# A change to a kernel

A Trainium2 kernel in raw Bass. Each change is traced through the code before it is run; then its result is given, and at the end why.

## The inputs

From the reference program:

~~~python
kernel_name = 'mk_gnn_ffn_d1_gnn_r16_8a17b1'
~~~

The reference program's inputs, by name, type and shape:

~~~text
x: float32 [6250, 256]
src: int32 [100000]
dst: int32 [100000]
L0_gnn_W_in: float32 [256, 256]
L0_gnn_b_in: float32 [256]
L0_gnn_Wl: float32 [4, 256, 256]
L0_gnn_bl: float32 [4, 256]
L0_gnn_Wg: float32 [4, 256, 256]
L0_gnn_bg: float32 [4, 256]
L0_gnn_gamma: float32 [4, 256]
L0_gnn_beta: float32 [4, 256]
L0_ffn_Wr: float32 [256, 8]
L0_ffn_br: float32 [8]
L0_ffn_W1: float32 [8, 256, 512]
L0_ffn_b1: float32 [8, 512]
L0_ffn_W2: float32 [8, 512, 256]
L0_ffn_b2: float32 [8, 256]
L0_ffn_gamma: float32 [256]
L0_ffn_beta: float32 [256]
~~~

## The kernel

This version passes the check below. Parts that the changes do not touch are left out, as marked.

~~~python
import concourse.bass as bass
from concourse import mybir
from contextlib import ExitStack
F32 = mybir.dt.float32
F16 = mybir.dt.float16
BF16 = mybir.dt.bfloat16
F8 = mybir.dt.float8e4
I32 = mybir.dt.int32
I16 = mybir.dt.int16
U32 = mybir.dt.uint32
U16 = mybir.dt.uint16
U8 = mybir.dt.uint8
# ... lines 13 to 15 left out
ds = bass.ds
P = 128
N = 6250
NE = 100000
D = 256
KC = D // P
T = -(-N // P)
# ... lines 23 to 30 left out
PK = 5
LANES = 11
PARTS = -(-P // LANES)
WP = -(-T * LANES // 4) * 4
HALFP = WP // 2
FIELDS = -(-T // PK)
W = PK * P
HALF = W // 2
MG = 4
MLOOP = (T - 1) // (2 * MG)
XT = 2 * MG
PLANES = 3
# ... lines 43 to 48 stand in the diff
FC = FF // P
PADDST = (T + 1) * P - P // 2 + 8
EPS = 1e-5
SPAN = 30000.0
ROWNORM = 16.0
CAPACITY = float(-(-N * 5 // (4 * EX)))
DIV = -(-2048 // LANES)
CONSTS = 13
SUP = RING
GR = LOOP + 1
ZSCALE = 1024.0
TINY = 1e-15
# ... lines 61 to 63 left out
def hold(eng, sem, value):
    eng.wait_ge(sem, value)
    eng.nop(nofuse=True)
class Steps:
# ... lines 68 to 76 left out
    def hold(self):
        hold(self.eng, self.sem, self.base + self.k)
def build(nc, x, src, dst, W_in, b_in, Wl, bl, Wg, bg, gamma, beta, Wr, br, W1, b1, W2, b2, fgamma, fbeta, out):
    assert all(e * DIV >> 11 == e // LANES for e in range(P)) and 2 * PARTS <= 24 and 2 * PAIRS == T - 1
    assert RING * LOOP == T - 1 and 2 * MG * MLOOP == T - 1 and NB <= 2 * 512 and FIELDS <= 10
    A = nc.dram_tensor("adjacency", [T, P, T, P // 4], I32).ap()
    AG = nc.dram_tensor("adjacency_general", [FIELDS * PK, PLANES, P, T, P], BF16).ap()
    ctx = ExitStack()
    with ctx:
# ... lines 86 to 89 left out
        tab = sb("tab", [P, 2 * T, 2 * D], F16)
        tabf = tab[:, :, :].rearrange("p t f -> p (t f)").bitcast(F32)
        X = tabf[:, 0:T * D].rearrange("p (t f) -> p t f", f=D)
        H = tabf[:, T * D:].rearrange("p (t f) -> p t f", f=D)
        spare = tabf[:, T * D:]
        stage = [spare[:, h * T * P:(h + 1) * T * P].bitcast(F8).rearrange("p (t m s) -> p t m s", m=MG, s=P)
                 for h in range(2)]
        stage32 = [spare[:, h * T * P:(h + 1) * T * P].bitcast(I32).rearrange("p (t m s) -> p t m s", m=MG, s=P // 4)
# ... lines 98 to 114 left out
        before = scratch(T)
# ... lines 116 to 137 left out
        region = sb("region", [P, RW])
        at[0] = 0
        def work(*shape):
            words = 1
            for k in shape:
                words *= k
            return part(region, words, RW)
        hot_s = work(SLOTS * WP // 2).bitcast(BF16).rearrange("p (j s) -> p j s", s=WP)
        hot_a = work(WIN * P // 2).bitcast(F16).rearrange("p (s j) -> p s j", j=WIN)
        at[0] = 0
        ghot_s = work(WIN * W // 2).bitcast(BF16).rearrange("p (j s) -> p j s", s=W)
        ghot_d = work(WIN * P // 2).bitcast(F16).rearrange("p (s j) -> p s j", j=WIN)
        gwords = work(W).bitcast(I32)
        gmasked = work(PLANES * W).bitcast(I32).rearrange("p (k s) -> p k s", s=W)
# ... lines 152 to 166 left out
        at[0] = 0
        Abuf = work((RING + 1) * T * P // 4)
        A_s = Abuf.bitcast(F8).rearrange("p (a m s) -> p a m s", m=T, s=P)
        A32_s = Abuf.bitcast(I32).rearrange("p (a w) -> p a w", a=RING + 1)
        AG_s = Abuf.bitcast(BF16).rearrange("p (a m s) -> p a m s", m=T, s=P)
        U = work(RING * D).rearrange("p (a f) -> p a f", f=D)
        uT = work(D).bitcast(F16).rearrange("p (a k n) -> p a k n", k=KC, n=P)
        at[0] += (RING + 1) * D
        Wl_s = region[:, at[0]:at[0] + LAYERS * KC * D].rearrange("p (l k f) -> p l k f", l=LAYERS, k=KC)
        at[0] -= (RING + 1) * D
        gT = region[:, at[0]:at[0] + RING * SUPW].rearrange("p (b n) -> p b n", n=SUPW)
        gx = Abuf[:, 0:2 * TOP * FC * SUPW].bitcast(F16).rearrange("p (b a f n) -> p b a f n", b=2, a=2, n=SUPW)
        assert RING * SUPW <= (RING + 4) * D
        lo_f = work((RING + 1) * D).rearrange("p (a f) -> p a f", f=D)
        acc_s, hs, Q, Z, Zn, Zg, hf = (work(D) for _ in range(7))
        mean_s = work(D).rearrange("p (k n) -> p k n", k=KC)
        xb = work(RING * D).rearrange("p (a f) -> p a f", f=D)
        bg_s = region[:, (RING + 1) * T * P // 4:(RING + 1) * T * P // 4 + LAYERS * D].rearrange("p (l f) -> p l f", f=D)
        assert at[0] <= RW and LAYERS * D == (RING + 1) * D
        Wsq = U[:, 0:KC, :]
        xnb = sb("xnb", [P, D])
        xnT = sb("xnT", [P, KC, P])
        iota = sb("iota", [P, P], F16)
        rep = sb("rep", [P, P, WIN], F16)
        iota_w = sb("iota_w", [P, W], I16)
        ident = sb("ident", [P, P])
        mean_w = sb("mean_w", [P, P])
        mean_last = sb("mean_last", [P, P])
        ones = sb("ones", [P, P])
        one_b = sb("one_b", [P, 1], BF16)
        zero_b = sb("zero_b", [P, P], BF16)
        tile_base = sb("tile_base", [P, T])
# ... lines 199 to 227 left out
        bound = sb("bound", [P, LAYERS])
# ... lines 229 to 234 left out
        wbound = sb("wbound", [P, LAYERS])
# ... lines 236 to 263 left out
        bank = [ctx.enter_context(nc.psum_tensor(f"bank{i}", [P, 512], F32)) for i in range(8)]
        T3 = [bank[i][:, 0:D].rearrange("p (k n) -> p k n", k=KC) for i in range(8)]
        acc = [bank[0], bank[1], bank[2], bank[7]]
# ... lines 267 to 270 left out
        x_in = [sem(f"x_in{c}") for c in range(MLOOP)]
        const_set = sem("const_set")
        pool_step = sem("pool_step")
        dve_setup = sem("dve_setup")
# ... lines 275 to 307 left out
        xnT_done = sem("xnT_done")
        xnT_copied = sem("xnT_copied")
        in_mm = sem("in_mm")
        h0_ready = sem("h0_ready")
        h0_summed = sem("h0_summed")
        hi0_ready = sem("hi0_ready")
        tab_ready = sem("tab_ready")
        hsum_ready = sem("hsum_ready")
        dve_start = sem("dve_start")
        mean_done = sem("mean_done")
        mean_copied = sem("mean_copied")
        ctx_done = sem("ctx_done")
        a_in = [sem(f"a_in{a}") for a in range(RING + 1)]
        plane_in = sem("plane_in")
        plane_used = sem("plane_used")
        agg_done = sem("agg_done")
        lo_ready = sem("lo_ready")
        u_ready = sem("u_ready")
# ... lines 326 to 329 left out
        wmax_set = sem("wmax_set")
        wsum_done = sem("wsum_done")
        wscale_set = sem("wscale_set")
        whi_done = sem("whi_done")
        wx_ready = sem("wx_ready")
# ... lines 335 to 390 left out
        CE = 4
        CF = 8
        OUT_PER = [16 * (LOOP + 1), 16 * LOOP, 16 * LOOP]
        def spans(f):
            return f * PK, min(PK, T - f * PK)
        def tiles(eng, step, n0):
            step(n0, 0, 0, RING)
            with eng.Fori(0, LOOP) as i:
                for a in range(RING):
                    step(n0 + (i * RING + a + 1), i * RING + a + 1, i, a)
        def rows(t):
# ... lines 402 to 407 stand in the diff
                    step(i * RING + u, i, u, P)
            step(T - 1, LOOP, 0, LAST)
        def columns_all(step):
            step(0, 0, 0)
            for i in range(MLOOP):
                for k in range(1, 2 * MG + 1):
                    step(i * (2 * MG) + k, k, i)
        def every_word(eng, step):
            with eng.Fori(0, T) as m:
                with eng.Fori(0, FIELDS) as g:
                    step(m * FIELDS + g, m, g)
# ... lines 419 to 421 left out
        def layers(eng, one):
            one(0, 0, False)
            with eng.Fori(1, LAYERS - 1) as l:
                one(l, l * T, False)
            one(LAYERS - 1, (LAYERS - 1) * T, True)
        @block.sync
        def _(sp):
            full = (CH - 1) * P * P
            rest = (NE - full) // P
# ... lines 431 to 436 left out
            for raw, v in ((raw_dst, dst), (raw_src, src)):
                sp.dma_start(raw[:, 0:CH - 1, :], v[0:full].rearrange("(k r e) -> r k e", r=P, e=P)).then_inc(edges_in, 16)
                sp.dma_start(raw[0:rest, CH - 1, :],
                             v[full:full + rest * P].rearrange("(r e) -> r e", e=P)).then_inc(edges_in, 16)
                sp.dma_start(raw[rest:rest + 1, CH - 1, 0:NE - full - rest * P],
                             v[full + rest * P:NE].rearrange("(r e) -> r e", r=1)).then_inc(edges_in, 16)
# ... lines 443 to 446 left out
            for c in range(MLOOP):
                t, n = 1 + c * XT, XT if c < MLOOP - 1 else XT - 1
                sp.dma_start(X[:, t:t + n, :], x[t * P:(t + n) * P, :].rearrange("(t p) f -> p t f", p=P)).then_inc(x_in[c], 16)
            sp.dma_start(X[0:LAST, T - 1, :], x[(T - 1) * P:N, :]).then_inc(x_in[MLOOP - 1], 16)
# ... lines 451 to 456 left out
            def write(h, m0, width):
                sp.wait_ge(staged, m0 + width + 1)
                sp.dma_start(A[:, :, ds(m0, width), :].rearrange("t p m s -> p t (m s)"),
                             stage32[h][:, :, 0:width, :].rearrange("p t m s -> p t (m s)")).then_inc(a_written[h], 16)
            with sp.Fori(0, MLOOP) as i:
                for h in range(2):
                    write(h, i * (2 * MG) + h * MG, MG)
            write(0, T - 1, 1)
            sp.wait_ge(a_written[0], 16 * (MLOOP + 2))
            sp.wait_ge(a_written[1], 16 * (MLOOP + 1))
            def layer_weights():
                sp.dma_start(bg_s, bg.rearrange("(o l) f -> o l f", o=1).to_broadcast([P, LAYERS, D])).then_inc(wl_in, 16)
                sp.dma_start(Wl_s, Wl.rearrange("l (k p) f -> p l k f", p=P)).then_inc(wl_in, 16)
# ... lines 470 to 484 stand in the diff
                    for k in range(PLANES):
                        sp.dma_start(AG[ds(g * PK, PK), k, :, ds(m, 1), :].rearrange("t p m s -> p t (m s)"),
                                     gstage[:, k, :].rearrange("p (t s) -> p t s", s=P)).then_inc(g_written, 16)
                every_word(sp, planes)
                sp.wait_ge(g_written, 16 * PLANES * (T * FIELDS + 1))
                sp.wait_ge(g_deg, T * FIELDS + 2)
                layer_weights()
                with sp.Fori(0, LAYERS) as l:
                    with sp.Fori(0, T) as t:
                        with sp.Fori(0, PLANES) as k:
                            hold(sp, plane_used, (l * T + t) * PLANES + k + 1)
                            sp.dma_start(AG_s[:, 0, :, :].rearrange("p m s -> p (m s)"),
                                         AG[ds(t, 1), ds(k, 1), :, :, :].rearrange("o q p m s -> (o q p) (m s)")
# ... lines 498 to 505 left out
            for a in range(TOP):
                e = sp.value_load(topi[0:1, a:a + 1], min_val=0, max_val=EX - 1)
                chosen.append(e)
                sp.dma_start(W1_s[:, a * KC:(a + 1) * KC, :],
                             W1[ds(e, 1), :, :].rearrange("o (k p) f -> p (o k) f", p=P)).then_inc(w1_in[a], 16)
                sp.dma_start(b1_s[:, a, :], b1[ds(e, 1), :].rearrange("o (p c) -> (o p) c", c=FC)).then_inc(w1_in[a], 16)
            for a, e in enumerate(chosen):
                sp.dma_start(b2_s[:, a, :], b2[ds(e, 1), :].to_broadcast([P, D])).then_inc(b2_in, 16)
            for a, e in enumerate(chosen):
                sp.dma_start(W2_s[:, a, :, :], W2[ds(e, 1), :, :].rearrange("o (p c) f -> p (o c) f", c=FC)).then_inc(w2_in, 16)
            def store(t, i, u, r):
                sp.wait_ge(out_ready, t + SUP + 1)
                sp.dma_start(out[ds(t * P, r), :], xb[0:r, u, :]).then_inc(out_out[u], 16)
# ... lines 519 to 522 left out
        def _(pool):
# ... lines 524 to 538 left out
                           allow_small_or_imprecise_dtypes=True).then_inc(const_set, 1)
            nc.gpsimd.iota(iota_w[:], pattern=[[1, W]], base=0, channel_multiplier=0,
                           allow_small_or_imprecise_dtypes=True).then_inc(const_set, 1)
            nc.gpsimd.iota(tile_base[:], pattern=[[P, T]], base=0, channel_multiplier=0,
                           allow_small_or_imprecise_dtypes=True).then_inc(const_set, 1)
            nc.gpsimd.iota(group_base[:], pattern=[[W, FIELDS]], base=0, channel_multiplier=0,
                           allow_small_or_imprecise_dtypes=True).then_inc(const_set, 1)
            nc.gpsimd.memset(mean_w[:], 1.0 / N).then_inc(const_set, 1)
            nc.gpsimd.memset(ones[:], 1.0).then_inc(const_set, 1)
            nc.gpsimd.memset(ones_b[:], 1.0).then_inc(const_set, 1)
            nc.gpsimd.memset(one_b[:], 1.0).then_inc(const_set, 1)
            nc.gpsimd.memset(zero_b[:], 0.0).then_inc(const_set, 1)
            nc.gpsimd.memset(half_c[:], -0.5).then_inc(const_set, 1)
            nc.gpsimd.iota(rep[:], pattern=[[1, P], [0, WIN]], base=0, channel_multiplier=0,
                           allow_small_or_imprecise_dtypes=True).then_inc(const_set, 1)
            pool.wait_ge(tab_ready, T)
            def again(t, i, u, r):
                hold(pool, x1_ready, t + 1)
                nc.gpsimd.dma_start(xb[0:r, u, :], x[ds(t * P, r), :]).then_inc(x2_in[u], 16)
            tiles3(pool, again)
            def rsqrt(t):
                r = rows(t)
                hold(pool, fvar_ready, t + 1)
                nc.gpsimd.tensor_scalar(sd[0:r, :], mv[0:r, 1:2], EPS, 1.0, ALU.add, ALU.mult).then_inc(pool_ffn, 1)
                hold(pool, pool_ffn, t + 1)
                nc.gpsimd.tensor_tensor(rs[0:r, :], sd[0:r, :], half_c[0:r, :], ALU.pow).then_inc(frstd_ready, 1)
            for t in range(T):
                rsqrt(t)
        @block.vector
        def _(dve):
# ... lines 569 to 572 left out
            dve.sem_inc(u_ready, RING)
# ... lines 574 to 628 left out
            own.done(v.tensor_scalar(mean_last[:], mean_w[:], valid[:, T - 1:T], None, ALU.mult))
# ... lines 630 to 634 left out
            def relative(m):
                start = dve.value_load(starts[0:1, m:m + 1], min_val=0, max_val=COLS - WIN)
                v.tensor_scalar(drel[m % 2][:], dstf[:, ds(start, WIN)], tile_base[:, m:m + 1], None,
# ... lines 638 to 645 left out
            def hots(m, k, i):
# ... lines 647 to 653 left out
                for at, j in enumerate(slots):
                    if m > 1:
                        dve.wait_ge(hot_used, freed(m, j))
                    v.tensor_scalar(hot_s[:, j, :], iota_w[:, 0:WP], src_col[:, ds(first_block[0] + j, 1)],
                                    src_w[:, ds(first_block[0] + j, 1)], ALU.is_equal, ALU.mult).then_inc(hot_ready, 1)
                    if m == 0 and at == 0:
                        hot_rows(0)
                    if at == 1:
                        dve.wait_ge(x_in[i] if k else x0_in, 32 if k and i == MLOOP - 1 else 16)
                        x_own.done(v.bn_stats(xst[:], X[:, m, :]))
                    if at == 2:
                        x_own.hold()
# ... lines 666 to 698 left out
            own.done(v.scalar_tensor_tensor(out=bound[:, 1:LAYERS], in0=gmax[:, 0:LAYERS - 1], scalar=ROWNORM,
# ... lines 700 to 705 left out
            dve.wait_ge(deg_done, MG + 1 + T + 1)
# ... lines 707 to 711 left out
            def general():
                def word(n, m, g):
                    with dve.Fori(0, COLS // WIN) as i:
                        for j in range(WIN):
                            q = (n * (COLS // WIN) + i) * WIN + j
                            c = ds(i * WIN + j, 1)
                            dve.wait_ge(g_used, q + 1)
                            v.tensor_scalar(ghot_d[:, :, j], iota[:], tile_base[:, ds(m, 1)], dstf[:, c], ALU.add,
                                            ALU.is_equal)
                            v.tensor_scalar(ghot_s[:, j, :], iota_w[:], group_base[:, ds(g, 1)], srcf[:, c], ALU.add,
# ... lines 722 to 734 left out
            own.done(v.scalar_tensor_tensor(out=bound[:, 0:1], in0=nstd[:], scalar=ROWNORM, in1=nmax[:, 1:2],
                                            op0=ALU.mult, op1=ALU.add))
            own.wait()
            own.done(v.tensor_scalar(bound[:], bound[:], 1e-30, 1.0 / SPAN, ALU.max, ALU.mult))
            own.wait()
            own.done(v.reciprocal(upscale[:], bound[:]))
# ... lines 741 to 756 left out
            def low(n, to, h, at, made):
                dve.wait_ge(made, n + 1)
                v.scalar_tensor_tensor(out=tab[:, to, D:2 * D], in0=h, scalar=c_write[:, ds(at, 1)],
                                       in1=tab[:, to, 0:D], op0=ALU.mult, op1=ALU.subtract).then_inc(tab_ready, 1)
            def add_rows(t, h):
                return v.scalar_tensor_tensor(out=hsum[:], in0=h, scalar=valid[:, ds(t, 1)], in1=hsum[:],
# ... lines 763 to 765 left out
            with dve.Fori(0, T // SEVEN) as i:
                for k in range(SEVEN):
                    first_low(i * SEVEN + k)
            dve.wait_ge(h0_summed, 1)
            own.done(v.tensor_copy(hsum[:], bank[5][:, D:2 * D]))
            own.wait()
            dve.wait_ge(tab_ready, T)
# ... lines 773 to 779 left out
            v.scalar_tensor_tensor(out=wbound[:], in0=wmax[:, LAYERS:], scalar=-1.0, in1=wmax[:, 0:LAYERS],
                                   op0=ALU.mult, op1=ALU.max).then_inc(wmax_set, 1)
            dve.wait_ge(wsum_done, 1)
            own.done(v.tensor_scalar(wbound[:], bank[6][:, 0:LAYERS], 1e-30, 1.0 / SPAN, ALU.max, ALU.mult))
            own.wait()
            v.reciprocal(wscale[:], wbound[:]).then_inc(wscale_set, 1)
            own.done(v.tensor_tensor(wmax[:, 0:LAYERS], wbound[:], bound[:], ALU.mult))
# ... lines 787 to 794 left out
            dve.sem_inc(wx_ready, 1)
# ... lines 796 to 800 left out
            def moments(t):
                end_own.at(t * CE)
                hold(dve, x1_ready, t + RING + 1)
                end_own.done(v.bn_stats(st[:], H[:, t, :]))
                end_own.hold()
# ... lines 806 to 808 left out
            def normal(t):
                end_own.at(t * CE + 2)
                dve.wait_ge(std2_ready, t + 1)
                end_own.done(v.reciprocal(rstd_all[:, ds(t, 1)], sd2[:]))
                end_own.wait()
                end_own.done(v.tensor_scalar(Zg, H[:, t, :], mv_all[:, t, 0:1], rstd_all[:, ds(t, 1)],
# ... lines 815 to 817 left out
            def one(l, n0, last):
                here, there = ((l + 1) & 1) * T, (l & 1) * T
                first = isinstance(l, int) and l == 0
# ... lines 821 to 824 left out
                start_own.hold()
                def step(n, t, i, a):
                    tile_own.at(n * CT)
                    tile_own.done(v.tensor_tensor(hs, tab[:, here + t, 0:D], tab[:, here + t, D:2 * D], ALU.add))
                    dve.wait_ge(lo_ready, n + 1)
                    tile_own.done(v.tensor_tensor(acc_s, acc[a][:, 0:D], lo_f[:, a, :], ALU.add))
                    tile_own.wait()
                    tile_own.done(v.tensor_scalar(Q, acc_s, c_read[:, ds(t, 1)], None, ALU.mult))
                    tile_own.wait()
                    v.scalar_tensor_tensor(out=U[:, 0, :], in0=hs, scalar=c_own[:, ds(t, 1)], in1=Q, op0=ALU.mult,
                                           op1=ALU.add).then_inc(u_ready, 1)
                    late = last and a < RING
# ... lines 837 to 839 left out
                    v.tensor_tensor(uT[:, 1, :, :], T3[3], uT[:, 0, :, :], ALU.subtract).then_inc(uT_split, 1)
                    if first and a in (1, 2):
                        dve.wait_ge(scan_in[a - 1], i * 16 + 16)
                        v.tensor_reduce(w_lim[:, ds(i + (a - 1) * 2 * EX, 1)], scan_s[a - 1], AX, ALU.max,
# ... lines 844 to 847 left out
                    tile_own.done(v.scalar_tensor_tensor(out=Z, in0=bank[4][:, 0:D], scalar=c_back[:, ds(n, 1)],
# ... lines 849 to 851 left out
                    tile_own.hold()
                    tile_own.done(v.bn_stats(st[:], Zn))
                    tile_own.hold()
# ... lines 855 to 865 left out
                    if not last:
# ... lines 867 to 871 left out
                    v.tensor_tensor(H[:, t, :], hf, xb[:, u, :], ALU.add).then_inc(x1_ready, 1)
                tiles(dve, step, n0)
                if last:
                    moments(T - 1)
                    normal(T - 1)
                if not last:
                    dve.wait_ge(tab_ready, (l + 2) * T)
                    dve.sem_inc(hsum_ready, 1)
                if first:
                    dve.wait_ge(scan_done, 2 * LOOP + 2)
# ... lines 882 to 885 left out
            layers(dve, one)
# ... lines 887 to 930 left out
            def choose(a):
                e = dve.value_load(topi[0:1, a:a + 1], min_val=0, max_val=EX - 1)
                v.tensor_copy(e_sel[:, a, :].unsqueeze(2), e_tab[:, :, ds(e, 1)]).then_inc(sel_ready, 1)
            def xf_low(t):
                i, u, r = t // SUP, t % SUP, rows(t)
                dve.wait_ge(xfT_copied, t + 1)
                v.scalar_tensor_tensor(out=xfT[:, i % 2, 1, :, u * P:u * P + r], in0=T3[3 + u % 2][:, :, 0:r],
# ... lines 938 to 970 left out
            def gathered(t):
# ... lines 972 to 975 left out
                hold(dve, y_taken, t + 1)
                own.done(v.bn_stats(st[0:r, :], Zg[0:r]))
                own.hold()
                v.bn_aggr(mv[0:r, :], st[0:r, :]).then_inc(fvar_ready, 1)
            def result(t):
# ... lines 981 to 988 left out
                v.scalar_tensor_tensor(out=xb[0:r, u, :], in0=Z[0:r], scalar=rs[0:r, :], in1=Zn[0:r], op0=ALU.mult,
# ... lines 990 to 1010 left out
            def b2_rows():
# ... lines 1012 to 1018 left out
                rest = b2c[few]
                for k in range(3):
                    own.done(v.tensor_copy(b2_part[few, k, :], rest))
                    own.wait()
                    if k < 2:
                        own.done(v.tensor_tensor(b2_rest[few, k, :], rest, b2_part[few, k, :], ALU.subtract))
                        own.wait()
                        rest = b2_rest[few, k, :]
# ... lines 1027 to 1061 left out
                mine(6)
                before(1, result)
                mine(7)
                if i == 0:
                    b2_rows()
                    for a in range(TOP):
                        w2_low(a)
            for i in range(GR + 1):
                ffn(i)
        @block.scalar
        def _(act):
            a = nc.scalar
# ... lines 1074 to 1080 stand in the diff
                    act.wait_ge(deg_done, m + 1)
                for f in sorted(range(PARTS), key=lambda f: f % 4):
                    n = min(LANES, P - f * LANES)
                    if f < 4:
                        hold(act, masks_ready, m * 4 + f + 1)
# ... lines 1086 to 1091 stand in the diff
                a.activation(X[:, t, :], bank[7][:, 0:D], ACT.Copy).then_inc(h0_ready, 1)
            def extract(m, k, i):
                act.wait_ge(xvar_ready, m + 1)
                a.activation(xsd[:], xmv[:, 1:2], ACT.Sqrt, bias=eps_c[:]).then_inc(xstd_ready, 1)
                if k:
                    act.wait_ge(xnT_done, m)
                    a.activation(xnT[:], T3[4], ACT.Copy).then_inc(xnT_copied, 1)
                    unpack(m - 1, k - 1, i)
                hold(act, xscale_ready, m + 1)
                a.activation(xnb[:], X[:, m, :], ACT.Identity, scale=xrs[:], bias=xnb_bias[:]).then_inc(xn_ready, 1)
                if k:
                    h0(m - 1)
                act.wait_ge(hot_used, (m + 1) * WIN)
                for half in range(2):
                    ins = a.activation(words[:, k % 2, half * HALFP:(half + 1) * HALFP],
# ... lines 1107 to 1115 stand in the diff
            def general():
                act.wait_ge(a_written[0], 16 * (MLOOP + 2))
                act.wait_ge(a_written[1], 16 * (MLOOP + 1))
                def word(n, m, g):
                    act.wait_ge(g_used, (n + 1) * COLS + WIN)
                    act.wait_ge(g_masked, n + 1)
                    for half in range(2):
                        ins = a.activation(gwords[:, half * HALF:(half + 1) * HALF], bank[half][:, 0:HALF], ACT.Copy)
                    ins.then_inc(g_words, 1)
                    act.wait_ge(g_masked, n + 2)
                    act.wait_ge(g_written, (n + 1) * (16 * PLANES))
                    act.wait_ge(g_deg, n + 1)
                    ins = a.activation(gstage, gmasked, ACT.Copy)
# ... lines 1129 to 1131 left out
            f = read_flag(act)
            with act.If(f == 1):
                general()
            act.wait_ge(sqrt_asked, 2)
            a.activation(root[:], degp[:], ACT.Sqrt).then_inc(sqrt_done, 1)
            def high(n, to, h, at, asked, done):
                act.wait_ge(asked, n + 1)
                a.activation(tab[:, to, 0:D], h, ACT.Copy, scale=c_write[:, ds(at, 1)]).then_inc(done, 1)
            act.wait_ge(a_written[0], 16 * (MLOOP + 2))
            act.wait_ge(a_written[1], 16 * (MLOOP + 1))
            act.wait_ge(scales_set, 1)
            with act.Fori(0, T // SEVEN) as i:
# ... lines 1144 to 1149 stand in the diff
            act.wait_ge(wx_ready, 1)
            def spread(t):
                act.wait_ge(var2_ready, t + 1)
# ... lines 1153 to 1160 stand in the diff
                    act.wait_ge(uT_done, n + 1)
                    a.activation(uT[:, 0, :, :], T3[3], ACT.Copy).then_inc(uT_copied, 1)
                    if last and s < RING:
                        spread(t - 1)
                    act.wait_ge(var_ready, n + 1)
                    a.activation(sd[:], mv[:, 1:2], ACT.Sqrt, bias=eps_c[:]).then_inc(std_ready, 1)
                    if not last:
                        high(n, there + t, hf, n + T, h_ready, hi_ready)
                    if isinstance(l, int) and l == 0 and s == 0:
                        act.wait_ge(scan_done, i * 2 + 2)
                        for b, w in enumerate((W1, W2)):
                            a.dma_start(scan_s[b], w.rearrange("e a b -> (e a b)").rearrange("(c p f) -> c p f", p=P, f=SCAN)[
                                ds(i, 1), :, :].rearrange("o p f -> (o p) f")).then_inc(scan_in[b], 16)
                tiles(act, step, n0)
                if last:
                    spread(T - 1)
            layers(act, one)
            act.wait_ge(xmean_done, 1)
            a.activation(mcol[:], bank[5][:, 0:KC], ACT.Copy).then_inc(xmean_copied, 1)
# ... lines 1180 to 1185 left out
            def xf_high(t):
                i, u, r = t // SUP, t % SUP, rows(t)
                act.wait_ge(xfT_done, t + 1)
                a.activation(xfT[:, i % 2, 0, :, u * P:u * P + r], T3[3 + u % 2][:, :, 0:r], ACT.Copy,
# ... lines 1190 to 1203 left out
            def w1_high_part(e):
                act.wait_ge(sel_ready, e + 1)
                act.wait_ge(w1_in[e], 32)
                for k in range(e * KC, (e + 1) * KC):
                    a.activation(W1x[:, 0, k, :], W1_s[:, k, :], ACT.Copy, scale=e_sel[:, e, 0:1]).then_inc(w1_high, 1)
            def w2_high_part(e):
                act.wait_ge(w2_in, 16 * TOP)
                a.activation(W2x[:, 0, e, :, :], W2_s[:, e, :, :], ACT.Copy, scale=e_sel[:, e, 1:2]).then_inc(w2_high, 1)
            def gelu(i, f):
# ... lines 1213 to 1222 left out
                a.activation(gx[:, i % 2, 0, f, 0:w], gT[:, q % RING, 0:w], ACT.Copy,
# ... lines 1224 to 1244 left out
        def _(pe):
            mm = nc.tensor.matmul
            pe.sem_inc(g_used, WIN)
            pe.sem_inc(agg_done, RING)
            pe.sem_inc(g_deg, 1)
            pe.sem_inc(plane_used, 1)
            pe.sem_inc(deg_done, MG + 1)
            pe.wait_ge(const_set, CONSTS)
            for s in range(2):
# ... lines 1254 to 1257 left out
                if s == 0:
                    pe.wait_ge(before_set, 1)
                    mm(bank[4][0:1, 0:T], ones[:, 0:1], before[:], start=True, stop=True).then_inc(starts_sum, 1)
            pe.wait_ge(hot_ready, 1)
            def clear(start):
                return mm(bank[6][:, 0:FIELDS * PK], zero_b[:], zero_b[:, 0:FIELDS * PK], start=start, stop=not start)
            def degrees(m, k):
                h, slot = k // MG % 2, k % MG
                hold(pe, staged, m + 2)
                for t in range(T):
                    ins = mm(bank[6][:, t:t + 1], stage[h][:, t, slot, :], one_b[:], start=False, stop=False)
                ins.then_inc(deg_done, 1)
            def counts(m, k, i):
# ... lines 1271 to 1276 left out
                for j in range(WIN):
                    if k and j == TURN_AT:
                        turn(m - 1)
                    if k and j == PRODUCT_AT:
                        product(m - 1)
# ... lines 1282 to 1284 left out
                    for half in range(2):
                        ins = mm(bank[k % 2 * 2 + half][:, 0:HALFP], hot_d[m % 2][:, :, j],
                                 hot_s[:, block + j, half * HALFP:(half + 1) * HALFP], start=j == 0, stop=j == WIN - 1)
                    ins.then_inc(hot_used, 1)
                if k:
                    degrees(m - 1, k - 1)
                    add_mean(m - 1, mean_w)
            def turn(t):
                pe.wait_ge(xn_ready, t + 1)
                for k in range(KC):
                    ins = nc.tensor.transpose(T3[4][:, k, :], xnb[:, k * P:(k + 1) * P], ident[:])
                ins.then_inc(xnT_done, 1)
            def product(t):
                pe.wait_ge(xnT_copied, t + 1)
                if isinstance(t, int) and t == 0:
                    pe.wait_ge(wts_in, WTS)
                mm(bank[7][:, 0:D], ones[0:1, :], bin_s[0:1, :], start=True, stop=False)
                for k in range(KC):
                    ins = mm(bank[7][:, 0:D], xnT[:, k, :], Win_s[:, k, :], start=False, stop=k == KC - 1)
                ins.then_inc(in_mm, 1)
            def add_mean(t, weights):
                pe.wait_ge(h0_ready, t + 1)
                return mm(bank[5][:, D:2 * D], weights[:], X[:, t, :], start=False,
                          stop=isinstance(t, int) and t == T - 1)
            for k in range(KC):
                mm(bank[5][:, D + k * P:D + (k + 1) * P], zero_b[:], zero_b[:], start=k == 0, stop=False)
            clear(True)
            columns_all(counts)
            turn(T - 1)
            pe.wait_ge(wsq_set, 1)
# ... lines 1315 to 1326 stand in the diff
                    def blocks(i, start, stop):
                        for j in range(WIN):
                            q = (n * (COLS // WIN) + i) * WIN + j
                            pe.wait_ge(g_hot, q + 1)
                            for half in range(2):
                                ins = mm(bank[half][:, 0:HALF], ghot_d[:, :, j], ghot_s[:, j, half * HALF:(half + 1) * HALF],
                                         start=start and j == 0, stop=stop and j == WIN - 1)
                            ins.then_inc(g_used, 1)
                    blocks(0, True, False)
                    with pe.Fori(1, COLS // WIN - 1) as i:
                        blocks(i, False, False)
                    blocks(COLS // WIN - 1, False, True)
                    hold(pe, g_staged, n + 2)
                    for k in range(PLANES):
                        for t in range(PK):
                            ins = mm(bank[6][:, ds(g * PK + t, 1)], gstage[:, k, t * P:(t + 1) * P], one_b[:],
                                     start=False, stop=False)
                    ins.then_inc(g_deg, 1)
                clear(True)
                every_word(pe, word)
                clear(False).then_inc(g_deg, 1)
            f = read_flag(pe)
            with pe.If(f == 1):
                general()
            def turn_u(n):
                pe.wait_ge(u_ready, RING + n + 1)
                pe.wait_ge(uT_split, n + 1)
                for k in range(KC):
# ... lines 1355 to 1361 stand in the diff
                for q, (a, b, k) in enumerate(parts):
                    ins = mm(bank[4][:, 0:D], uT[:, a, k, :], Wx[:, b, l, k, :], start=q == 0, stop=q == len(parts) - 1)
                ins.then_inc(mm_done, 1)
            def mean(l):
                pe.wait_ge(hsum_ready, l + 1)
                for k in range(KC):
# ... lines 1368 to 1376 stand in the diff
                    ins = mm(bank[5][:, D:2 * D], mean_s[:, k, :], Wg_s[:, l * KC + k, :], start=k == 0, stop=k == KC - 1)
                ins.then_inc(ctx_done, 1)
            def fast():
                def aggregate(l, n, a, i, last_l):
                    here = ((l + 1) & 1) * T
                    if a == RING and l:
                        pe.wait_ge(tab_ready, (l + 1) * T - 1)
                    pe.wait_ge(u_ready, n + 1)
                    hold(pe, a_in[a], (l + 1) * 16 if a == RING else (l * LOOP + i + 1) * 16)
                    for m in range(T):
                        if last_l is not None and m == BEFORE_T:
# ... lines 1388 to 1414 stand in the diff
                        for k in range(PLANES):
                            pe.wait_ge(plane_in, (n * PLANES + k + 1) * 16)
                            for m in range(T):
                                ins = mm(acc[a][:, :], AG_s[:, 0, m, :], tab[:, here + m, :],
                                         start=k == 0 and m == 0, stop=k == PLANES - 1 and m == T - 1)
                            ins.then_inc(plane_used, 1)
                        pe.wait_ge(plane_used, (n + 1) * PLANES + 1)
                        pe.sem_inc(agg_done, 1)
                        turn_u(n)
                        product_u(n, l)
                    tiles(pe, step, l * T)
# ... lines 1426 to 1432 left out
            mm(bank[6][:, 0:3 * EX], ones[:], e_lim[:], start=True, stop=True).then_inc(lim_sum, 1)
            pe.wait_ge(hsum_ready, LAYERS + 1)
            for k in range(KC):
                ins = mm(bank[5][:, k:k + 1], hsum[:, k * P:(k + 1) * P], mean_w[:, 0:1], start=True, stop=True)
            ins.then_inc(xmean_done, 1)
            pe.wait_ge(xmean_copied, 1)
            for k in range(KC):
                ins = mm(bank[5][0:1, 0:EX], mcol[:, k:k + 1], Wr_s[:, k, :], start=k == 0, stop=k == KC - 1)
            ins.then_inc(logits_done, 1)
            def turn(t):
# ... lines 1443 to 1446 left out
                for k in range(KC):
                    ins = nc.tensor.transpose(T3[3 + u % 2][:, k, 0:r], xf_s[0:r, t % (4 * SUP), k * P:(k + 1) * P],
                                              ident[0:r, 0:r])
                ins.then_inc(xfT_done, 1)
            for u in range(SUP):
                turn(u)
            pe.wait_ge(w_ready, 1)
            mm(bank[5][:, 0:TOP], ones[0:1, :], ra[:, 9, 0:TOP], start=True, stop=True).then_inc(w_spread, 1)
            SPLIT = ((0, 0), (0, 1), (1, 0))
            def up(i, f):
# ... lines 1457 to 1464 left out
                for b, c in SPLIT:
                    for k in range(KC):
                        ins = mm(bank[q % RING][:, 0:w], W1x[:, b, f // FC * KC + k, f % FC:FF:FC], xfT[:, i % 2, c, k, 0:w],
# ... lines 1468 to 1470 left out
            def down(t):
# ... lines 1472 to 1478 left out
                mm(bank[5 + u][0:r, 0:D], ones_b[0:3, 0:r], b2_part[0:3, 0, :], start=True, stop=False)
                n = 0
                for f in range(TOP * FC):
                    for b, c in SPLIT:
                        ins = mm(bank[5 + u][0:r, 0:D], gx[:, i % 2, b, f, u * P:u * P + r], W2x[:, c, f // FC, f % FC, :],
# ... lines 1484 to 1486 left out
            for i in range(GR + 1):
                for u, part in enumerate(((0, 1, 2), (3, 4, 5), (6, 7))):
# ... lines 1489 to 1491 left out
                    for k in ((0,), (1, 2), ())[u]:
                        if k < in_group(i + 1):
                            turn((i + 1) * SUP + k)
# ... lines 1495 to 1514 left out
~~~

## The check

Each version is built for the chip and then run in the instruction-level simulator with its race detector on. The run must end, and the outputs must be finite and agree with the reference within bounds. A version can fail by a data race, a semaphore race, a deadlock, NaN or inf, wrong values, a read of memory that it has not written, or a refusal by the build. The simulator fills memory that was never written with NaN and refuses most reads of bytes that still belong to an earlier tile. The race detector takes semaphore waits and drains, with what follows from them, as order. Queue order serves between TensorE's matmuls and transposes, except in the row-tile case below; on another engine it does not order a compute instruction's write after an earlier compute instruction's read, whatever the distance. It also counts as data races, when nothing orders them, two engines on one PSUM bank and 32-partition quadrant, reads included; two matmuls from different row tiles of one tiling mode into one bank and quadrant; and two Pool instructions in which different Q7 cores both read or both write the same 16 partitions, the cores being counted from each operand's start partition. A wait on an engine's compute instruction covers its earlier compute instructions. Most reads of SBUF or PSUM bytes last written under another tensor's name are refused, padding included.

## Change 1, to the kernel above

~~~diff
--- before.py
+++ after.py
@@ -43,6 +43,14 @@
 RING = 3
 LOOP = (T - 1) // RING
 LAYERS = 4
+LEAD = 3
+CATCH_UP = {3: {5: ("bound", 0), 8: ("turn", 0), 14: ("context", 0), 22: ("product", 0)},
+            4: {5: ("turn", 1), 12: ("product", 1), 43: ("turn", 2)},
+            5: {3: ("product", 2), 31: ("turn", 3), 39: ("product", 3)},
+            6: {19: ("turn", 4), 26: ("product", 4)},
+            7: {6: ("turn", 5), 13: ("product", 5), 46: ("turn", 6)},
+            8: {3: ("product", 6), 33: ("turn", 7), 40: ("product", 7)},
+            9: {20: ("turn", 8), 28: ("product", 8)}}
 SEVEN = 7
 assert T % SEVEN == 0
 EX, FF, TOP = 8, 512, 2
@@ -402,6 +410,8 @@
             return P if t < T - 1 else LAST
         def in_group(i):
             return min(SUP, T - i * SUP) if 0 <= i < GR else 0
+        def slot_of(n):
+            return (n - 1) % RING if n else RING
         def tiles3(eng, step):
             with eng.Fori(0, LOOP) as i:
                 for u in range(RING):
@@ -470,15 +480,20 @@
                 sp.dma_start(b1_all[:], b1.rearrange("e (p c) -> p e c", c=FC)).then_inc(b1_in, 16)
                 sp.dma_start(Wg_s, Wg.rearrange("l (k p) f -> p (l k) f", p=P)).then_inc(wl_in, 16)
             def fast():
+                def load(n, t, i, a):
+                    sp.wait_ge(agg_done, n + 1)
+                    sp.dma_start(A32_s[:, a, :],
+                                 A[ds(t, 1), :, :, :].rearrange("o p m s -> (o p) (m s)")).then_inc(a_in[a], 16)
+                for n in range(LEAD):
+                    load(n, n, 0, slot_of(n))
                 layer_weights()
-                def one(l, n0, last):
-                    def load(n, t, i, a):
-                        sp.wait_ge(agg_done, n + 1)
-                        sp.dma_start(A32_s[:, a, :],
-                                     A[ds(t, 1), :, :, :].rearrange("o p m s -> (o p) (m s)")).then_inc(a_in[a], 16)
-                    tiles(sp, load, n0)
-                with sp.Fori(0, LAYERS) as l:
-                    one(l, l * T, False)
+                for n in range(LEAD, RING + 1):
+                    load(n, n, 0, slot_of(n))
+                with sp.Fori(1, LOOP - 1) as i:
+                    for a in range(RING):
+                        load(i * RING + a + 1, i * RING + a + 1, i, a)
+                with sp.Fori(1, LAYERS - 1) as l:
+                    tiles(sp, load, l * T)
             def general():
                 def planes(n, m, g):
                     sp.wait_ge(g_staged, n + 2)
@@ -1074,7 +1089,7 @@
             act.sem_inc(scan_done, 2)
             for s in (staged, words_ready, uT_copied, uT_split, g_words, g_staged):
                 act.sem_inc(s, 1)
-            def unpack(m, k, i):
+            def unpack(m, k, i, between=None):
                 h, slot = k // MG % 2, k % MG
                 if slot == 0:
                     act.wait_ge(a_written[h], 16 * (i + k // (2 * MG) + 1))
@@ -1086,6 +1101,8 @@
                     counts = masked8[:, f % 4, 0:T * LANES, f // 4].rearrange("p (t s) -> p t s", s=LANES)
                     ins = a.activation(stage[h][:, :, slot, f * LANES:f * LANES + n], counts[:, :, 0:n], ACT.Copy,
                                        saturate=False)
+                    if between and f == 4:
+                        between()
                 ins.then_inc(staged, 1)
             def h0(t):
                 hold(act, in_mm, t + 1)
@@ -1107,9 +1124,10 @@
                                        bank[k % 2 * 2 + half][:, 0:HALFP], ACT.Copy)
                 ins.then_inc(words_ready, 1)
             columns_all(extract)
-            unpack(T - 1, 2 * MG, MLOOP - 1)
-            act.wait_ge(xnT_done, T)
-            a.activation(xnT[:], T3[4], ACT.Copy).then_inc(xnT_copied, 1)
+            def last_rows():
+                act.wait_ge(xnT_done, T)
+                a.activation(xnT[:], T3[4], ACT.Copy).then_inc(xnT_copied, 1)
+            unpack(T - 1, 2 * MG, MLOOP - 1, last_rows)
             h0(T - 1)
             act.wait_ge(sqrt_asked, 1)
             a.activation(nstd[:], nmax[:, 0:1], ACT.Sqrt).then_inc(sqrt_done, 1)
@@ -1144,6 +1162,10 @@
                 for k in range(SEVEN):
                     t = i * SEVEN + k
                     a.activation(tab[:, T + t, 0:D], X[:, t, :], ACT.Copy, scale=c_write[:, ds(t, 1)]).then_inc(hi0_ready, 1)
+            def mean_copy(l):
+                act.wait_ge(mean_done, l + 1)
+                a.activation(mean_s, T3[5], ACT.Copy).then_inc(mean_copied, 1)
+            mean_copy(0)
             act.wait_ge(wscale_set, 1)
             for l in range(LAYERS):
                 a.activation(Wx[:, 0, l, :, :], Wl_s[:, l, :, :], ACT.Copy, scale=wscale[:, l:l + 1]).then_inc(whi_done, 1)
@@ -1153,8 +1175,8 @@
                 a.activation(sd2[:], mv_all[:, t, 1:2], ACT.Sqrt, bias=eps_c[:]).then_inc(std2_ready, 1)
             def one(l, n0, last):
                 there = (l & 1) * T
-                act.wait_ge(mean_done, l + 1)
-                a.activation(mean_s, T3[5], ACT.Copy).then_inc(mean_copied, 1)
+                if not (isinstance(l, int) and l == 0):
+                    mean_copy(l)
                 def step(n, t, i, s):
                     act.wait_ge(agg_done, n + RING + 1)
                     a.activation(lo_f[:, s, :], acc[s][:, D:2 * D], ACT.Copy).then_inc(lo_ready, 1)
@@ -1315,12 +1337,12 @@
             for k in range(KC):
                 ins = mm(bank[2][:, 0:D], ones[:], Wsq[:, k, :], start=k == 0, stop=k == KC - 1)
             ins.then_inc(norms_done, 1)
+            product(T - 1)
             degrees(T - 1, 2 * MG)
-            product(T - 1)
-            add_mean(T - 1, mean_last).then_inc(h0_summed, 1)
             clear(False).then_inc(deg_done, 1)
             pe.wait_ge(bad_set, 1)
             mm(bank[4][:, 0:1], ones[:], bad[:], start=True, stop=True).then_inc(bad_sum, 1)
+            add_mean(T - 1, mean_last).then_inc(h0_summed, 1)
             def general():
                 def word(n, m, g):
                     pe.wait_ge(g_words, n + 1)
@@ -1355,7 +1377,7 @@
                     ins = nc.tensor.transpose(T3[3][:, k, :], U[:, 0, k * P:(k + 1) * P], ident[:])
                 ins.then_inc(uT_done, 1)
             def product_u(n, l):
-                if l == 0:
+                if isinstance(n, int) and n == 0:
                     pe.wait_ge(wx_ready, 1)
                 pe.wait_ge(uT_split, n + 2)
                 parts = [(a, b, k) for a, b in ((0, 0), (0, 1), (1, 0)) for k in range(KC)]
@@ -1368,9 +1390,9 @@
                     ins = mm(T3[5][:, k, :], hsum[:, k * P:(k + 1) * P], mean_w[:] if l else ident[:], start=True,
                              stop=True)
                 ins.then_inc(mean_done, 1)
-                if l == 0:
-                    pe.wait_ge(wmax_set, 1)
-                    mm(bank[6][:, 0:LAYERS], ones[:], wbound[:], start=True, stop=True).then_inc(wsum_done, 1)
+            def weight_bound():
+                pe.wait_ge(wmax_set, 1)
+                mm(bank[6][:, 0:LAYERS], ones[:], wbound[:], start=True, stop=True).then_inc(wsum_done, 1)
             def context(l):
                 pe.wait_ge(mean_copied, l + 1)
                 for k in range(KC):
@@ -1388,27 +1410,63 @@
                             turn_u(n - 1)
                         if last_l is not None and m == BEFORE_MM:
                             product_u(n - 1, last_l)
-                        if a == RING and l == 0:
-                            pe.wait_ge(tab_ready, m + 1)
                         if a == RING and m == T - 1:
                             mean(l)
                         ins = mm(acc[a][:, :], A_s[:, a, m, :], tab[:, here + m, :], start=m == 0, stop=m == T - 1)
                     ins.then_inc(agg_done, 1)
                     if a == RING:
                         context(l)
-                def rest(l):
-                    with pe.Fori(0, LOOP) as i:
+                def rest(l, i0):
+                    with pe.Fori(i0, LOOP - i0) as i:
                         for a in range(RING):
                             aggregate(l, l * T + i * RING + a + 1, a, i, l)
-                for l in range(LAYERS):
-                    aggregate(l, l * T, RING, 0, l - 1 if l else None)
-                    rest(l)
+                def lead():
+                    for c in range(T // SEVEN + LEAD - 1):
+                        for n in range(LEAD):
+                            if not 0 <= c - n < T // SEVEN:
+                                continue
+                            a = slot_of(n)
+                            if c == n:
+                                pe.wait_ge(u_ready, n + 1)
+                                hold(pe, a_in[a], 16)
+                            for m in range((c - n) * SEVEN, (c - n + 1) * SEVEN):
+                                if n == 0:
+                                    pe.wait_ge(tab_ready, m + 1)
+                                ins = mm(acc[a][:, :], A_s[:, a, m, :], tab[:, T + m, :], start=m == 0, stop=m == T - 1)
+                            if c - n == T // SEVEN - 1:
+                                ins.then_inc(agg_done, 1)
+                    mean(0)
+                def catch_up(n):
+                    a = slot_of(n)
+                    pe.wait_ge(u_ready, n + 1)
+                    hold(pe, a_in[a], ((n - 1) // RING + 1) * 16)
+                    for m in range(T):
+                        what, k = CATCH_UP[n].get(m, (None, 0))
+                        if what == "bound":
+                            weight_bound()
+                        if what == "context":
+                            context(0)
+                        if what == "turn":
+                            turn_u(k)
+                        if what == "product":
+                            product_u(k, 0)
+                        ins = mm(acc[a][:, :], A_s[:, a, m, :], tab[:, T + m, :], start=m == 0, stop=m == T - 1)
+                    ins.then_inc(agg_done, 1)
+                lead()
+                for n in CATCH_UP:
+                    catch_up(n)
+                rest(0, max(CATCH_UP) // RING)
+                for l in range(1, LAYERS):
+                    aggregate(l, l * T, RING, 0, l - 1)
+                    rest(l, 0)
                 turn_u(LAYERS * T - 1)
                 product_u(LAYERS * T - 1, LAYERS - 1)
             def general():
                 def layer(l, here):
                     pe.wait_ge(tab_ready, (l + 1) * T)
                     mean(l)
+                    if l == 0:
+                        weight_bound()
                     context(l)
                     def step(n, t, i, a):
                         pe.wait_ge(u_ready, n + 1)
~~~

### Trace

1. The diff in order.
- Constants: LEAD = 3 and CATCH_UP, a table for tiles 3 to 9.
- `slot_of(n)`: 0→3, 1→0, 2→1, 3→2, 4→0.
- SP `fast`: loads of tiles 0 to 2 (Abuf slots 3, 0, 1; a_in) move ahead of `layer_weights()`. Tile 3, `Fori(1, LOOP - 1)` and `Fori(1, LAYERS - 1)` follow.
- ACT `unpack` gains `between`. `last_rows` (xnT, xnT_copied) runs inside the last unpack.
- ACT `mean_copy(0)` moves ahead of the wait on wscale_set. `one` skips it for layer 0.
- PE: `product(T - 1)` goes before `degrees`, and the last `add_mean` after bad_sum (banks 7, 6, 5, 4).
- PE `product_u`: wx_ready is awaited only at n = 0.
- PE `weight_bound` is split out of `mean` (bank 6, wsum_done).
- PE `fast`: `lead`, `catch_up`, `rest(l, i0)`; `general` calls `weight_bound` itself.

2. Numbers. T = 49, LOOP = 16, T // SEVEN = 7, and acc = banks 0, 1, 2, 7. Tile 0 takes bank 7, tile 1 bank 0, tile 2 bank 1, tile 3 bank 2.

3. SP early loads. Do they overwrite live bytes in Abuf? They wait for agg_done 1, 2, 3, which PE's `pe.sem_inc(agg_done, RING)` meets early, so that wait guards nothing. The guard is `sp.wait_ge(a_written[0], 16 * (MLOOP + 2))` with its twin. The last write waits for `staged` T + 1, set by ACT's last unpack, which follows the last words and their matmuls. `layer_weights` as printed contains no wait that the loads lost. This closes.

4. The last unpack. Does `last_rows` form a cycle? The order of f is 0, 4, 8, 1, ..., so `f == 4` comes second. ACT then waits for xnT_done 49, set by `turn(T - 1)`, which PE issues before it needs xnT_copied 49 in `product(T - 1)`. `degrees` waits for staged 50 after that, and ACT goes on unpacking. No cycle. Bank 7 was read by h0(47), which the earlier `add_mean` in `counts` waited for.

5. `add_mean(T - 1)` after bad_sum. DVE waits for deg_done before the bad count, and for h0_summed only later, after its first_low loop. PE waits for bad_set, then for h0_ready 49, which ACT reaches unaided. This closes.

6. `lead`, run by hand. c = 0: n = 0, `u_ready` ≥ 1, a_in[3] ≥ 16, then tab_ready 1 to 7 for m = 0..6. c = 1: n = 0 with m = 7..13, then n = 1 with u_ready ≥ 2 and m = 0..6 already covered. c = 8: n = 2 with m = 42..48 ends. Each tile accumulates in its own bank, so a `start=True` clears bits of no other open group; the Trainium skill's PSUM page limits the clear to one bank and the quadrants written. `dve.sem_inc(u_ready, RING)` supplies 3, so u_ready ≥ 3 for n = 2 is met. agg_done then stands at 3 + 3 = 6. `mean(0)` waits for hsum_ready 1, which DVE can give after tab_ready 49. This closes.

7. `catch_up(3)`. It starts with `pe.wait_ge(u_ready, n + 1)`, that is u_ready ≥ 4. Only then does m = 5 run ("bound", 0), which calls `weight_bound()`. Can u_ready reach 4 before that?
- The printed increments are the 3 above and one per DVE tile in `step`: `op1=ALU.add).then_inc(u_ready, 1)`. That turn_u(n) waits for `RING + n + 1` shows no other units are counted: the fourth unit is tile 0's U.
- DVE reaches tile 0 in `layers(dve, one)`, which stands after `dve.wait_ge(wsum_done, 1)`.
- wsum_done is incremented only by `weight_bound`, whose fast-path call is in `catch_up(3)`, after the wait for 4.
- ACT offers no way round: it waits for `wscale_set`, which DVE sets after wsum_done, before its own tile 0.

So PE waits for DVE's fourth u_ready, and DVE waits for PE's wsum_done. In the old code `mean(0)`, inside the aggregate of tile 0, issued that matmul under u_ready ≥ 1, so the ring was open. Bank 2 is free for tile 3, so no data need stands behind the wait, but the printed wait still holds the queue. This is a certain deadlock on the fast path.

8. Is the fast path the one taken? The general branch hangs on a flag read in lines left out. `general` calls `weight_bound` right after `mean(0)` and is free of this cycle. The printed names make the general branch the exception (bad_sum, PLANES), and the drawn edges, 100000 random edges over 6250 nodes, give small counts that suit the fast one.

9. The new loop bounds. What is the second argument of Fori? `layers` runs one(0), `Fori(1, LAYERS - 1)`, then one(3): it is correct only if that argument is an exclusive stop. hsum_ready agrees: 1 + 3 non-last layers + 1 at the end = LAYERS + 1. `blocks` in `general` agrees too. With a stop, `sp.Fori(1, LOOP - 1)` runs i = 1..14 and omits tiles 46 to 48, `sp.Fori(1, LAYERS - 1)` omits layer 3, and `pe.Fori(3, 13)` ends at tile 39. PE would then wait for tab_ready 97 in layer 1 while DVE waits for tile 40: agg_done stands at 43, and ACT needs 44. A second hang of the same class, reached only if the first were absent.

10. `product_u` with wx_ready only at n = 0. product_u(0, 0) is issued first in the PE queue, so the later ones are covered. `context(0)` at m = 14 waits for mean_copied 1, which `mean_copy(0)` on ACT gives before the wscale_set wait. Both close.

11. Ranking. The wait of step 7 is met on every schedule, right after `lead`, before any result exists. The bounds of step 9 lie behind it. No earlier race or bank conflict was found: the banks of tiles 0 to 2 are ordered by tab_ready. The forecast is a hang in which PE waits on u_ready 4 and DVE on wsum_done.

Verdict before the run: it deadlocks (chance of passing: 4 in 100).

### Result

The version failed with a data race.

~~~text
RaceCondition: Single-core race (core 0)
WRITE(region) without proper synchronization with prior op READ(region) which is DVE instruction #1464, but this WRITE is only synchronized with DVE instructions through #1456.
Prior Instruction I-11756 : DVE TensorReduce out=[dt.float32@wmax_set+7:[[8, 128], [1, 1]]] in=[dt.float32@region_set+9856:[[11136, 128], [1, 512]]] op=AluOpType.min axis=AxisListType.X  update:S[dve_setup]++1
Current Instruction I-16118 : ACT Activation wait:S[mean_done]>=1 out=[dt.float32@region_set+10112:[[11136, 128], [1, 256]]] in=[dt.float32@bank5_set:[[512, 128], [1, 256]], 0, 1, 0] func=ActivationFunctionType.Copy  update:S[mean_copied]++1
~~~

## Trying a fix

The DVE TensorReduce reads region words 9856 to 10367, which is layer 3 of `Wl_s` (8320 + 3 * 512). The ACT copy writes `mean_s`, words 10112 to 10367. The moved `mean_copy(0)` waits only for mean_done, so it can overwrite weights that DVE reduces and that both engines still turn into `Wx`. It must follow `wx_ready`, as before the change; that is still before PE's need in `context(0)`. Two hangs found by the trace lie behind it. Step 7: tile 3 waits for u_ready 4 before it issues the bound matmul, though its bank 2 has no earlier tile. Step 9: `layers` shows that Fori's second argument is an exclusive stop, so three new bounds drop tiles 46 to 48, layer 3 and PE's tiles from 40 on.

~~~diff
--- before.py
+++ after.py
@@ -490,8 +490,8 @@
                 for n in range(LEAD, RING + 1):
                     load(n, n, 0, slot_of(n))
-                with sp.Fori(1, LOOP - 1) as i:
+                with sp.Fori(1, LOOP) as i:
                     for a in range(RING):
                         load(i * RING + a + 1, i * RING + a + 1, i, a)
-                with sp.Fori(1, LAYERS - 1) as l:
+                with sp.Fori(1, LAYERS) as l:
                     tiles(sp, load, l * T)
             def general():
@@ -1166,9 +1166,9 @@
                 act.wait_ge(mean_done, l + 1)
                 a.activation(mean_s, T3[5], ACT.Copy).then_inc(mean_copied, 1)
-            mean_copy(0)
             act.wait_ge(wscale_set, 1)
             for l in range(LAYERS):
                 a.activation(Wx[:, 0, l, :, :], Wl_s[:, l, :, :], ACT.Copy, scale=wscale[:, l:l + 1]).then_inc(whi_done, 1)
             act.wait_ge(wx_ready, 1)
+            mean_copy(0)
             def spread(t):
                 act.wait_ge(var2_ready, t + 1)
@@ -1418,5 +1418,5 @@
                         context(l)
                 def rest(l, i0):
-                    with pe.Fori(i0, LOOP - i0) as i:
+                    with pe.Fori(i0, LOOP) as i:
                         for a in range(RING):
                             aggregate(l, l * T + i * RING + a + 1, a, i, l)
@@ -1439,5 +1439,6 @@
                 def catch_up(n):
                     a = slot_of(n)
-                    pe.wait_ge(u_ready, n + 1)
+                    if n > RING:
+                        pe.wait_ge(u_ready, n + 1)
                     hold(pe, a_in[a], ((n - 1) // RING + 1) * 16)
                     for m in range(T):
~~~

`wx_ready` puts the copy after every use of `Wl_s`. Tile 3 can now issue the bound matmul at m = 5; its turn at m = 8 still waits for u_ready 4, and tiles from 4 on keep their bank guard. The loops cover every tile and layer. The remaining risk is a left-out DVE wait, likely on ctx_done, placed before tile 0's U, which would block the turn ahead of `context(0)`, or another early reuse of region. Chance of passing: 77 in 100.

The patched version deadlocked.

~~~text
DeadlockException: Deadlock detected!
simulate(): machine quiescent with 10 timeline(s) still parked — deadlock:
  Core 0: DVE waits for PE, PE waits for DVE.
  The program has branches, so an instruction said to be still to come may never run.
  Core 0: DVE is stuck at I-11782 (TensorTensor, kernel.py:838): ctx_done (Sem158) is 0 and must be >= 1. PE I-30031 (Matmult, kernel.py:1399) would add 1, but comes 10 instructions after I-30020, where PE is stuck; 7 more instructions would add to it.
  Core 0: PE is stuck at I-30020 (EventSemaphore, just before kernel.py:1377): u_ready (Sem167) is 3 and must be >= 4. DVE I-11792 (TensorScalarPtr, kernel.py:849) would add 1, but comes 6 instructions after I-11782, where DVE is stuck; 11 more instructions would add to it.
[cut]
~~~

### A second try, on top of the first

The first race is gone, and the bound matmul now issues; another fault that these hid shows, the one the first forecast named as a risk. DVE is stuck at I-11782, ahead of tile 0's u_ready I-11792, because ctx_done is 0 and must be 1. PE's I-30031, in `context(0)`, would add it. PE is stuck at I-30020 in `turn_u(0)`, where RING + 0 + 1 = 4 and u_ready holds only the 3 seeded units. CATCH_UP[3] puts the turn at m = 8 and the context at m = 14, so each engine waits for the other. Before the change `context(0)` followed tile 0's aggregate and came before that turn. The repair swaps those two entries: context after the bound, then turn, then product. DVE's wait, likely in the left-out start of `one`, stays.

~~~diff
--- before.py
+++ after.py
@@ -45,5 +45,5 @@
 LAYERS = 4
 LEAD = 3
-CATCH_UP = {3: {5: ("bound", 0), 8: ("turn", 0), 14: ("context", 0), 22: ("product", 0)},
+CATCH_UP = {3: {5: ("bound", 0), 8: ("context", 0), 14: ("turn", 0), 22: ("product", 0)},
             4: {5: ("turn", 1), 12: ("product", 1), 43: ("turn", 2)},
             5: {3: ("product", 2), 31: ("turn", 3), 39: ("product", 3)},
~~~

`context(0)` needs only mean_copied 1, which follows `wx_ready`, and that chain needs only the bound matmul at m = 5. DVE can then pass ctx_done and write tile 0's U, so the turn at m = 14 gets u_ready 4. For tiles 4 to 9 each turn and product comes after the aggregate it needs. A race in a left-out reuse of region or of a bank remains possible, mainly around the early loads. Chance of passing: 82 in 100.

The patched version passed the check.

The pass confirms the swapped order and clears the race and the hang that were reported. The patched version was not run on a chip, and the `if n > RING:` guard and the three bounds were not tested alone. The patch cures the faults and gives up the early `mean_copy(0)`. "It must follow `wx_ready`" holds only while `mean_s` shares words with `Wl_s`; placing `mean_s` elsewhere could also serve. The place of DVE's ctx_done wait is in left-out lines; the deadlock message shows that it comes before tile 0's U.

## Why change 1 failed

The message gives the first rule: a write needs an ordered end of the earlier read. Before the change the copy followed `act.wait_ge(wscale_set, 1)`, ACT's own reads of `Wl_s` and `act.wait_ge(wx_ready, 1)`.

A chip is harmed too. By the code, ACT overwrites layer 3's k = 1 block before `a.activation(Wx[:, 0, l, :, :], Wl_s[:, l, :, :], ...)` can read it, and the Trainium skill's TensorE page calls ACT strict FIFO. On the fast path the cycle of step 7 keeps `wscale_set` from coming, so the version as changed would hang before that read. The lost weights would give wrong values once every hang on that path is opened, or on the general path.

The second fault is a matter of queue order: a wait must not stand ahead of the instruction that its producer waits for. In the aggregate of tile 0, `context(l)` kept that order before the change.

The trace in hindsight. Step 10 failed twice. It closed the moved copy on "which `mean_copy(0)` on ACT gives before the wscale_set wait", checking only the semaphore. It never asked which bytes `mean_s` shares. The rewind `at[0] -= (RING + 1) * D` after `Wl_s` shows that later buffers alias the weights, and all the sizes are printed. It also closed `context(0)` without asking what the turn six matmuls earlier waits for. The DVE wait that closes that cycle is in left-out lines, but the moved order of the two table entries could be seen.

Step 11's "No earlier race" is therefore false. `mean(0)` ends `lead`, before the `u_ready` wait of `catch_up(3)`, so the copy comes ahead of the cycle in step 7. That cycle follows from the printed lines, but no run showed it by itself: the first try removed it together with the race.

The short loops of step 9 follow from `layers` and were not run alone either. Where step 9 puts the stop is one tile late: `turn_u(n - 1)` for tile 39 is issued inside tile 40's aggregate, so ACT would already stand at `act.wait_ge(uT_done, n + 1)` in tile 39 and would never come to ask for agg_done 44.

Step 8's remark that the drawn edges suit the fast path was a guess. The race does not need it, since `mean_copy(0)` stands outside that branch. The deadlock of the first try stands at lines of `fast`'s queue order, which bears the guess out.

To carry over. When a write is moved earlier on its queue, compute the byte range of its destination in a hand-carved region and list every pending reader and writer of aliased views, on the same engine and on others. The write's own input semaphore orders it after those accesses only if its producer is itself ordered after them, or is a compute instruction that comes later on the same engine as those accesses, where they are compute too. When steps are reordered on a queue, also check that no wait now stands ahead of what its producer needs.
